# A change to a kernel

A Trainium2 kernel in raw Bass. Each change is traced through the code before it is run; then its result is given, and at the end why.

## The inputs

The reference program's inputs, by name, type and shape:

~~~text
x: float32 [3125, 128]
src: int32 [100000]
dst: int32 [100000]
edge_type_4: int32 [100000]
edge_weight: float32 [100000]
L0_gnn_W1w: float32 [128, 128]
L0_gnn_W1b: float32 [128]
L0_gnn_U1w: float32 [128, 128]
L0_gnn_U1b: float32 [128]
L0_gnn_W2w: float32 [128, 128]
L0_gnn_W2b: float32 [128]
L0_gnn_U2w: float32 [128, 128]
L0_gnn_U2b: float32 [128]
L0_gnn_W3w: float32 [128, 128]
L0_gnn_W3b: float32 [128]
L0_gnn_U3w: float32 [128, 128]
L0_gnn_U3b: float32 [128]
L0_gnn_bn_g: float32 [128]
L0_gnn_bn_b: float32 [128]
L0_gnn_m_w0: float32 [128, 128]
L0_gnn_m_b0: float32 [128]
L0_gnn_m_bng: float32 [128]
L0_gnn_m_bnb: float32 [128]
L0_gnn_m_w1: float32 [128, 128]
L0_gnn_m_b1: float32 [128]
L1_gnn_W: float32 [4, 128, 128]
L1_gnn_attn_src: float32 [4, 4, 32]
L1_gnn_attn_dst: float32 [4, 4, 32]
L1_gnn_bias: float32 [128]
L1_gnn_ln_gamma: float32 [128]
L1_gnn_ln_beta: float32 [128]
L2_gnn_q_w: float32 [128, 128]
L2_gnn_q_b: float32 [128]
L2_gnn_k_w: float32 [128, 128]
L2_gnn_v_w: float32 [128, 128]
L2_gnn_out_w: float32 [128, 128]
L2_gnn_out_b: float32 [128]
L2_gnn_g1: float32 [128]
L2_gnn_b1: float32 [128]
L2_gnn_lin1_w: float32 [512, 128]
L2_gnn_lin1_b: float32 [512]
L2_gnn_lin2_w: float32 [128, 512]
L2_gnn_lin2_b: float32 [128]
L2_gnn_g2: float32 [128]
L2_gnn_b2: float32 [128]
L3_gnn_Wm: float32 [257, 128]
L3_gnn_bm: float32 [128]
L3_gnn_W1: float32 [256, 128]
L3_gnn_b1: float32 [128]
L3_gnn_W2: float32 [128, 128]
L3_gnn_b2: float32 [128]
~~~

## The kernel

This version passes the check below. Parts that the changes do not touch are left out, as marked.

~~~python
from contextlib import ExitStack, contextmanager
import concourse.bass as bass
from concourse import mybir
F32 = mybir.dt.float32
F16 = mybir.dt.float16
BF16 = mybir.dt.bfloat16
I32 = mybir.dt.int32
ALU = mybir.AluOpType
ACT = mybir.ActivationFunctionType
AX = mybir.AxisListType
P = 128
N, D, E = 3125, 128, 100000
# ... lines 13 to 15 left out
HALF = 14
BODY = 2 * HALF
TURNS = 28
T = BODY * TURNS
EP = P * T
LAST = E - (P - 1) * T
assert EP >= E and 0 < LAST <= T
RING = 4
LOOPS = T // (RING * HALF)
AHEAD = RING * HALF
assert T == LOOPS * RING * HALF
GROUP = 3
SIZES = [3, 2, 3, 2]
PER_HALF = len(SIZES)
# ... lines 30 to 43 left out
assert (NB - 1) % TOGETHER == 0
BY_SCALAR = (0, 2, 4)
BY_VECTOR = tuple(n for n in range(PLACED) if n not in BY_SCALAR)
assert all(n < PLACED - HOT_LAG for n in BY_SCALAR)
assert PLACED % HOTS == 0 and GROUPS % DEEP == 0 and POOLED % TABS == 0 and sum(SIZES) + PER_HALF == HALF and N == 2 * HALF_N + 1
# ... lines 49 to 58 left out
assert N % ID_ROW == 0
# ... lines 60 to 79 left out
    eng.nop(nofuse=True)
# ... lines 81 to 127 left out
    m.arena = sb("arena", [P, ARENA])
# ... lines 129 to 144 left out
class Arena:
    def __init__(self, m):
        self.m, self.at = m, 0
    def __call__(self, *shape, dt=F32):
# ... lines 149 to 154 left out
        assert self.at <= ARENA, self.at
# ... lines 156 to 162 left out
def setup_phase(nc, m, I):
    with phase(nc, "setup_phase") as sem:
# ... lines 165 to 218 left out
        with nc.Block() as block:
# ... lines 220 to 366 left out
            def _(eng):
# ... lines 368 to 381 left out
                assert step(eng.tensor_copy(dstf, dst)) == S_DSTF
                assert step(eng.tensor_scalar(dst_c, dstf, float(-HALF_N), None, ALU.add)) == S_DSTC
# ... lines 384 to 389 left out
                assert step(eng.tensor_scalar(lane_i, lane_n, -1.0, 0.0, ALU.add, ALU.max)) == S_LANE
# ... lines 391 to 394 left out
                assert step(eng.tensor_tensor(whole, dstf[:, T - 1:T], prev_lastf, ALU.is_equal)) == S_WHOLE
# ... lines 396 to 452 left out
assert NB % BY == 0
# ... lines 454 to 456 left out
assert CLEARING < EARLY <= ZEROED and EARLY - 2 <= GROUPED
SMALL = len(COLUMNS) + 1 + len(ROWS) + 1 + 5 + 1
def grouped(g):
    first = (g // PER_HALF) * HALF + sum(SIZES[:g % PER_HALF]) + g % PER_HALF
    return list(range(first, first + SIZES[g % PER_HALF]))
# ... lines 462 to 465 left out
def layer0_edges(nc, m, I):
    with phase(nc, "layer0_edges") as sem:
# ... lines 468 to 484 left out
        assert A.at <= IDS_AT
        ps = m.psum
        sums = ps[:, 7, 0:GROUP * SLOT].rearrange("p (k c) -> p k c", c=SLOT)
        first = sem("lane_first_row")
# ... lines 489 to 512 left out
        with nc.Block() as block:
# ... lines 514 to 563 left out
            def _(eng):
                eng.indirect_dma_start(out=xr[1][:, HALF - 1, :], out_offset=None, in_=I["x"],
                                       in_offset=bass.IndirectOffsetOnAxis(ap=m.lane_first[:, 0:1], axis=0)).then_inc(first, 16)
# ... lines 567 to 591 left out
            def _(eng):
# ... lines 593 to 602 left out
                eng.wait_ge(first, 16)
# ... lines 604 to 768 left out
    def __init__(self, eng, sem, start=0):
        self.eng, self.sem, self.n = eng, sem, start
# ... lines 771 to 781 left out
    for step in range(len(CHUNKS) + len(stages) - 1):
# ... lines 783 to 785 left out
def layer0_nodes(nc, m, I):
    with phase(nc, "layer0_nodes") as sem:
# ... lines 788 to 790 left out
        assert len(agg) == TABS
# ... lines 792 to 841 left out
        with nc.Block() as block:
# ... lines 843 to 976 left out
            def _(eng):
# ... lines 978 to 997 left out
                    eng.tensor_tensor(rT[:, at:at + n], rT[:, at:at + n], m.xT[:, at:at + n], ALU.mult).then_inc(rx_made, 1)
                def moments(made, x, k):
                    at, n = REALCH[k]
                    eng.wait_ge(made, k + 1)
                    v.put(eng.bn_stats(st_b[:, k, :], x[:, at:at + n]))
                def norm(var, root, scaled, g, b):
                    v.wait()
                    eng.bn_aggr(mv_b, st_b).then_inc(var, 1)
                    eng.wait_ge(root, 1)
                    v.then(eng.reciprocal(sd_b, sd_b))
                    v.then(eng.tensor_tensor(scale, sd_b, c(g), ALU.mult))
                    v.then(eng.tensor_tensor(sd_b, mv_b[:, 0:1], scale, ALU.mult))
                    eng.tensor_tensor(shift, c(b), sd_b, ALU.subtract).then_inc(scaled, 1)
                    eng.wait_ge(scaled, 1)
                for k, (at, n) in enumerate(CHUNKS):
                    f, o, x, u = (t[:, at:at + n] for t in (fT, oT, m.xT, uT))
                    eng.wait_ge(f_made, k + 1)
                    v.then(eng.tensor_tensor(f, f, x, ALU.subtract))
                    v.then(eng.tensor_tensor(f, f, u, ALU.mult))
                    eng.tensor_tensor(o, f, x, ALU.add).then_inc(o_made, 1)
                    moments(o_made, oT, k)
                norm(var1, root1, scale1, "L0_gnn_bn_g", "L0_gnn_bn_b")
                for k in range(NCH):
                    moments(g_made, gT, k)
                norm(var2, root2, scale2, "L0_gnn_m_bng", "L0_gnn_m_bnb")
                def outputs(k):
                    b0, b1 = blocks(k)
                    eng.wait_ge(y_sum, k + 1)
                    eng.tensor_tensor(y[:, b0:b1, :], ps[:, 2 + k % 2, 0:CHUNKS[k][1]].rearrange("p (b f) -> p b f", f=D), m.xN[:, b0:b1, :], ALU.add).then_inc(y_made, 1)
                    eng.wait_ge(y_made, k + 1)
                    for b in range(b0, b1):
                        v.put(eng.bn_stats(st_n[:, b, :], y[:, b, :]))
                    v.wait()
                    for b in range(b0, b1):
                        v.put(eng.bn_aggr(mv_n[:, b, :], st_n[:, b, :]))
                    v.wait()
                    eng.engine_nop().then_inc(varn, 1)
                def norm_behind(k):
                    b0, b1 = blocks(k)
                    eng.wait_ge(rootn, k + 1)
                    v.then(eng.reciprocal(sd_n[:, b0:b1], sd_n[:, b0:b1]))
                    for b in range(b0, b1):
                        v.put(eng.tensor_scalar(m.xN[:, b, :], y[:, b, :], mv_n[:, b, 0:1], sd_n[:, b:b + 1], ALU.subtract, ALU.mult))
                    v.wait()
                    eng.engine_nop().then_inc(x_made, 1)
                def scores(k):
                    for b in range(*blocks(k)):
                        eng.wait_ge(tab_sum, b + 1)
                        if b >= TAB_TILES:
                            eng.wait_ge(stored[b % TAB_TILES], 16 * (b // TAB_TILES))
                        sc = ps[:, 6 + b % 2, 0:2 * RH]
                        eng.tensor_copy(own_scores[b % TAB_TILES], sc[:, 0:RH].rearrange("p (r h) -> p r h", h=H1)).then_inc(tab_e, 1)
                        eng.tensor_copy(ed[:, b, :], sc[:, RH:2 * RH]).then_inc(ed_made, 1)
                in_turns((outputs, None, norm_behind, None, scores))
class LoopSteps(Steps):
    def __init__(self, eng, sem, before):
        Steps.__init__(self, eng, sem)
        self.before = before
    def wait(self):
        self.eng.wait_ge(self.sem, self.before + self.n)
FLOOR = -1e28
COLS = HALF + 1
def maxima_step(eng, step, resets, e, fwd, top, gap):
    n = fwd.shape[1] * COLS
    def flat(t):
        return t.rearrange("p a t -> p (a t)")
    if step == 0:
        return eng.tensor_copy(e[:, :, 0:1], fwd[:, :, HALF:COLS])
    if step == 1:
        return eng.tensor_tensor_scan(flat(fwd), resets[:, 0:n], flat(e), -BIG, ALU.add, ALU.max)
    if step == 2:
        return eng.tensor_tensor_scan(flat(top)[:, ::-1], resets[:, 1:n + 1][:, ::-1], flat(fwd)[:, ::-1], -BIG, ALU.add, ALU.max)
# ... lines 1070 to 1075 stand in the diff
APART = HALF - DIRECT
MASKED1 = REL * APART
IN_PSUM = 6
WEIGHED1 = 2
def layer1_edges(nc, m, I):
    with phase(nc, "layer1_edges") as sem:
        A = Arena(m)
        states = A(2 * HALF * R1)
        rows = [states[:, h * HALF * R1:(h + 1) * HALF * R1].rearrange("p (t f) -> p t f", f=R1) for h in range(2)]
        ed_in = [A(HALF, RH) for _ in range(RING)]
        ed = [A(RH, COLS) for _ in range(2)]
        apart_sb = A(HALF - IN_PSUM, REL * D)
        apart = [apart_sb[:, t, :] if t < HALF - IN_PSUM else m.psum[:, 8 - HALF + t, :] for t in range(HALF)]
        feat = [A(HALF, HS) for _ in range(RING - 1)]
        W = HALF * HS
        feat.append(m.xT[:, 0:W].rearrange("p (t f) -> p t f", f=HS))
        e, fwd, *top = ([m.xT[:, W + k * RH * COLS:W + (k + 1) * RH * COLS].rearrange("p (a t) -> p a t", t=COLS) for k in range(4)]
                        + [A(RH, COLS) for _ in range(2)])
        gap = [A(RH, COLS) for _ in range(2)]
        ex = [m.psum[:, h, 0:RH * COLS].rearrange("p (a t) -> p a t", t=COLS) for h in range(2)]
        sums = [A(RH, COLS) for _ in range(2)]
        weight = [m.psum[:, h, RH * COLS:RH * COLS + APART * H1].rearrange("p (t a) -> p t a", a=H1) for h in range(2)]
        old = m.lane_end[:, 0:REL * D]
        keeps = [A(HALF) for _ in range(2)]
        all_keeps = [A(RH * COLS) for _ in range(RING)]
        resets = [A(RH * COLS + 1) for _ in range(2)]
        hot = [A(HALF, REL) for _ in range(2)]
        idx = [A(HALF, dt=I32) for _ in range(RING)]
        ed_first = A(RH)
        SUM, MAX = REL * D, REL * D + RH
        ed_landed, ed_first_in = [sem(f"dst_scores_landed{k}") for k in range(RING)], sem("first_scores_landed")
        begun, ed_turned = sem("buffers_begun"), sem("dst_scores_turned")
        all_kept = sem("keeps_spread")
        scored, weighed, summed = sem("score_steps"), sem("weight_steps"), sem("sum_steps")
        exped, hot_made, masked, filled = sem("exponentials"), sem("relations_staged"), sem("features_apart"), sem("state_columns_filled")
        direct, carried = sem("last_columns_apart"), sem("running_maxima_carried")
        marks, kept = sem("resets_staged"), sem("keeps_staged")
        staged = [sem(f"indices_staged{k}") for k in range(RING)]
        landed = [sem(f"features_landed{k}") for k in range(RING)]
        stored, rows_free = sem("states_stored"), sem("states_free")
        def nth(i, k):
            return i * RING + k
        def half(i, k):
            return (i + k // RING, k % RING)
        def sums_before(i, k):
            return i * (RING * SUMS1) + (k + 1) * SUMS1
        def weighed_before(i, k):
            return i * (RING * WEIGHED1) + (RING + k) * WEIGHED1
        def masked_before(i, k):
            return i * (RING * MASKED1) + (RING + k) * MASKED1
        def edges(i, k):
            return bass.ds(i * (RING * HALF) + k * HALF, HALF)
        def inner(t):
            return t[:, :, 1:COLS].rearrange("p a t -> p t a")
        with nc.Block() as block:
            @block.sync
            def _(eng):
                def load(i, k):
                    eng.dma_start(ed_in[k % RING], lanes(m.seg_dst)[:, edges(i, k), :]).then_inc(ed_landed[k % RING], 16)
                def turn(i, last):
                    for k in range(RING):
                        hold(eng, ed_turned, 2 * nth(i, k) + 2)
                        if not last:
                            load(i, k + RING)
                        hold(eng, summed, sums_before(i, k) + SUMS1)
                        hold(eng, filled, 2 * nth(i, k) + 4)
                        eng.dma_start(lanes(m.rows1)[:, edges(i, k), :], rows[k % 2]).then_inc(stored, 16)
                        hold(eng, stored, 16 * RING * i + 16 * k + 16)
                        eng.nop().then_inc(rows_free, 1)
                for k in range(RING):
                    load(0, k)
                with eng.Fori(0, LOOPS - 1) as i:
                    turn(i, False)
                turn(LOOPS - 1, True)
            @block.gpsimd
            def _(eng):
                eng.indirect_dma_start(out=ed_first, out_offset=None, in_=m.dst1,
                                       in_offset=bass.IndirectOffsetOnAxis(ap=m.lane_first[:, 0:1], axis=0)).then_inc(ed_first_in, 16)
                with eng.Fori(0, LOOPS) as i:
                    for k in range(RING):
                        hold(eng, staged[k], i + 1)
                        hold(eng, masked, masked_before(i, k) - (RING - 1) * MASKED1)
                        hold(eng, direct, DIRECT * (nth(i, k) + 1))
# ... lines 1159 to 1162 left out
            def _(eng):
# ... lines 1164 to 1175 left out
                def fill(k):
                    eng.activation(rows[k % 2][:, :, SUM:MAX], inner(sums[k % 2]), ACT.Copy).then_inc(filled, 1)
                    eng.activation(rows[k % 2][:, :, MAX:R1], inner(top[k]), ACT.Copy).then_inc(filled, 1)
# ... lines 1179 to 1192 left out
                def exponentials(i, k):
                    hold(eng, landed[k], 16 * HALF * (i + 1))
                    eng.activation(idx[k], m.src_rel[:, edges(i, RING + k)], ACT.Copy).then_inc(staged[k], 1)
                    hold(eng, scored, SCORES1 * nth(i, k) + SCORES1 + 1)
# ... lines 1197 to 1200 left out
                    stage_resets(*half(i, k + 2))
# ... lines 1202 to 1205 left out
                            eng.activation(apart[t][:, r * D:(r + 1) * D], feat[k][:, t, 0:D], ACT.Copy, scale=hot[k % 2][:, t, r:r + 1]).then_inc(masked, 1)
                def turn(i, last):
                    for k in range(RING):
                        eng.wait_ge(hot_made, nth(i, k) + 1)
                        eng.wait_ge(weighed, weighed_before(i, k) + 2)
                        set_apart(i, k, range(APART // 2))
                        if k + 1 < RING or not last:
                            exponentials(*half(i, k + 1))
                        set_apart(i, k, range(APART // 2, APART))
                        hold(eng, summed, sums_before(i, k))
                        if k + AHEAD1 < RING or not last:
                            spread_keeps(*half(i, k + AHEAD1))
                            hold(eng, scored, SCORES1 * nth(i, k + AHEAD1 - 1) + 2)
                            turn_scores(*half(i, k + AHEAD1), ed[(k + AHEAD1 - 1) % 2][:, :, HALF])
                        stage_keeps(*half(i, k + 1))
                        eng.wait_ge(rows_free, nth(i, k) + 1)
                        fill((k - 1) % RING)
                exponentials(0, 0)
                eng.wait_ge(scored, SCORES1 + 2)
                turn_scores(0, 2, ed[1][:, :, HALF])
                with eng.Fori(0, LOOPS - 1) as i:
                    turn(i, False)
                turn(LOOPS - 1, True)
                eng.wait_ge(summed, sums_before(LOOPS, 0))
                fill(RING - 1)
            @block.vector
            def _(eng):
                f = Steps(eng, begun)
                for keeps_of in all_keeps:
                    f.put(eng.memset(keeps_of, 0.0))
                for h in range(2):
                    f.put(eng.memset(resets[h], -BIG))
                    f.put(eng.memset(sums[h], 0.0))
                f.put(eng.memset(e[:, :, 0:1], -BIG))
                f.put(eng.memset(top[RING - 1], -BIG))
                eng.wait_ge(begun, 10)
                eng.engine_nop().then_inc(carried, 1)
                eng.engine_nop().then_inc(rows_free, 3)
                eng.engine_nop().then_inc(scored, 1)
                eng.engine_nop().then_inc(weighed, RING * WEIGHED1)
                eng.engine_nop().then_inc(summed, SUMS1)
                f.then(eng.memset(rows[1][:, HALF - 1, :], 0.0))
                def score(i, k, step):
                    now = e[:, :, 1:COLS]
                    eng.wait_ge(scored, SCORES1 * nth(i, k) + step + 1)
                    if step == 0:
                        eng.wait_ge(ed_turned, 2 * nth(i, k) + 2)
                        eng.wait_ge(all_kept, nth(i, k) + 1)
                        ed_cols = ed[k % 2].rearrange("p a t -> p (a t)")
                        ins = eng.tensor_tensor_scan(ed_cols, all_keeps[k], ed_cols, 0.0, ALU.mult, ALU.add)
                    elif step == 1:
                        eng.wait_ge(landed[k], 16 * HALF * (i + 1))
                        eng.wait_ge(marks, nth(i, k) + 1)
                        ins = eng.tensor_tensor(now, feat[k][:, :, D:HS].rearrange("p t a -> p a t"), ed[k % 2][:, :, 1:COLS], ALU.add)
                    elif step == 2:
                        ins = eng.scalar_tensor_tensor(out=now, in0=now, scalar=0.2, in1=now, op0=ALU.mult, op1=ALU.max)
                    else:
                        if step == 3:
                            eng.wait_ge(carried, nth(i, k) + 1)
                        ins = maxima_step(eng, step - 2, resets[k % 2], e, fwd, top[k], gap[k % 2])
                    ins.then_inc(scored, 1)
                def weigh(i, k, step):
                    if step == 0:
                        eng.wait_ge(exped, nth(i, k) + 1)
                        eng.tensor_reduce(weight[k % 2], ex[k % 2][:, :, 1:APART + 1].rearrange("p (r a) t -> p t a r", a=H1), AX.X, ALU.add).then_inc(weighed, 1)
                    else:
                        eng.wait_ge(weighed, weighed_before(i, k) + 1)
                        by_head = feat[k][:, 0:APART, 0:D].rearrange("p t (a d) -> p t a d", d=D1)
                        eng.tensor_tensor(by_head, by_head, spread(weight[k % 2], 3, [P, APART, H1, D1]), ALU.mult).then_inc(weighed, 1)
                def weigh_apart(i, k):
                    for t in range(APART, HALF):
                        ins = eng.tensor_tensor(apart[t].rearrange("p (r a d) -> p r a d", a=H1, d=D1),
# ... lines 1278 to 1284 stand in the diff
                    eng.wait_ge(rows_free, nth(i, k) + 2)
                    eng.wait_ge(kept, nth(i, k) + 1)
                    eng.wait_ge(all_kept, nth(i, k) + 1)
                    v.put(eng.tensor_tensor(old.rearrange("p (a d) -> p a d", d=D1), before[:, 0:SUM].rearrange("p (a d) -> p a d", d=D1),
# ... lines 1289 to 1294 stand in the diff
                            eng.wait_ge(masked, masked_before(i, k) + REL * (j + 1))
                        elif j == APART:
                            eng.wait_ge(direct, DIRECT * (RING + nth(i, k) + 1))
# ... lines 1298 to 1324 stand in the diff
def carry_sums(nc, m, states, chunks, heads):
    with phase(nc, f"carry_sums_{heads}") as sem:
        A = Arena(m)
        W, C, H, DH = chunks * P, chunks, heads, P // heads
        R = W + 2 * C * H
        wide = [A(3, P) for _ in range(C)]
        run = [A(3, P + 1) for _ in range(C)]
        ex = [A(2, P) for _ in range(C)]
        add = [A(2, P) for _ in range(C)]
        row = A(R)
        new_max = A(C * H)
        dm = A(2, C * H)
        part = A(W + C * H)
        ps = m.psum
        assert A.at <= KEPT_AT
        kept_in = m.arena[:, KEPT_AT:KEPT_AT + NB * D].rearrange("p (b f) -> p b f", f=D)
        bias = m.rows[:, ROWS.index("L1_gnn_bias"), :]
        row_in, fixed = sem("first_rows_landed"), sem("first_rows_fixed")
        vec = sem("vector_steps")
        wide_made, turned = sem("states_spread"), sem("states_turned")
        exps_of, exped = sem("exponents"), sem("exponentials")
        run_made, back = sem("lanes_summed"), sem("lane_sums_turned")
        merge_of, merge_exp = sem("merge_exponents"), sem("merge_exponentials")
        merged = sem("rows_merged")
        def head(k, t):
            return t.rearrange("p (a d) -> p a d", d=DH)[:, :, 0]
        with nc.Block() as block:
            @block.gpsimd
            def _(eng):
                eng.indirect_dma_start(out=row, out_offset=None, in_=states,
                                       in_offset=bass.IndirectOffsetOnAxis(ap=m.first_end[:, 0:1], axis=0)).then_inc(row_in, 16)
                eng.wait_ge(merged, 1)
                eng.indirect_dma_start(out=states, out_offset=bass.IndirectOffsetOnAxis(ap=m.first_fix[:, 0:1], axis=0),
                                       in_=row, in_offset=None).then_inc(fixed, 16)
                eng.wait_ge(fixed, 16)
            @block.tensor
            def _(eng):
                for c in range(C):
                    eng.wait_ge(wide_made, c + 1)
                    for k in range(3):
                        t = eng.transpose(ps[:, c, k * P:(k + 1) * P], wide[c][:, k, :], m.ident[:, :])
                    t.then_inc(turned, 1)
                for c in range(C):
                    eng.wait_ge(run_made, c + 1)
                    for k in range(3):
                        t = eng.transpose(ps[:, 4 + c, k * P:(k + 1) * P], run[c][:, k, 0:P], m.ident[:, :])
                    t.then_inc(back, 1)
            @block.scalar
            def _(eng):
                for c in range(C):
                    eng.wait_ge(exps_of, c + 1)
                    eng.activation(ex[c], ex[c], ACT.Exp).then_inc(exped, 1)
                eng.wait_ge(merge_of, 1)
                eng.activation(dm, dm, ACT.Exp).then_inc(merge_exp, 1)
            @block.vector
            def _(eng):
                v = Steps(eng, vec)
                end = m.lane_end
                for c in range(C):
                    v.put(eng.tensor_copy(wide[c][:, 0, :], end[:, c * P:(c + 1) * P]))
                    for k in range(2):
                        at = W + k * C * H + c * H
                        v.put(eng.tensor_copy(wide[c][:, 1 + k, :].rearrange("p (a d) -> p a d", d=DH), spread(end[:, at:at + H], 2, [P, H, DH])))
                    v.put(eng.memset(run[c][:, 0:2, 0:1], 0.0))
                    v.put(eng.memset(run[c][:, 2, 0:1], -BIG))
                    v.wait()
                    eng.engine_nop().then_inc(wide_made, 1)
                for c in range(C):
                    eng.wait_ge(turned, c + 1)
                    v.then(eng.tensor_tensor_scan(run[c][:, 2, 1:P + 1], m.whole_neg[:, :], ps[:, c, 2 * P:3 * P], -BIG, ALU.add, ALU.max))
                    v.put(eng.tensor_tensor(ex[c][:, 1, :], ps[:, c, 2 * P:3 * P], run[c][:, 2, 1:P + 1], ALU.subtract))
                    v.then(eng.tensor_tensor(ex[c][:, 0, :], run[c][:, 2, 0:P], m.whole_neg[:, :], ALU.add))
# ... lines 1397 to 1434 left out
def layer1_nodes(nc, m, I):
    with phase(nc, "layer1_nodes") as sem:
# ... lines 1437 to 1455 left out
        assert A.at <= KEPT_AT
# ... lines 1457 to 1616 left out
def layer2_edges(nc, m, I):
    with phase(nc, "layer2_edges") as sem:
# ... lines 1619 to 1640 left out
        exped, filled = sem("exponentials"), sem("state_columns_filled")
# ... lines 1642 to 1646 left out
        def nth(i, k):
            return i * RING + k
        def half(i, k):
            return (i + k // RING, k % RING)
        def edges(i, k):
            return bass.ds(i * (RING * HALF) + k * HALF, HALF)
        with nc.Block() as block:
            @block.sync
            def _(eng):
                def load(i, k):
                    eng.dma_start(q[k % RING], lanes(m.seg_rows)[:, edges(i, k), :]).then_inc(q_in[k % RING], 16)
                def turn(i, last):
                    for k in range(RING):
# ... lines 1660 to 1662 left out
                        hold(eng, sums_made, nth(i, k) + 2)
# ... lines 1664 to 1668 left out
                with eng.Fori(0, LOOPS - 1) as i:
                    turn(i, False)
                turn(LOOPS - 1, True)
            @block.gpsimd
            def _(eng):
                eng.indirect_dma_start(out=q[RING - 1][:, HALF - 1, :], out_offset=None, in_=m.query2,
                                       in_offset=bass.IndirectOffsetOnAxis(ap=m.lane_first[:, 0:1], axis=0)).then_inc(q_first, 16)
                with eng.Fori(0, LOOPS) as i:
                    for k in range(RING):
                        hold(eng, staged[k], i + 1)
                        hold(eng, free[k], i + 1)
                        for j in range(HALF):
                            eng.indirect_dma_start(out=kv[k][:, j, :], out_offset=None, in_=m.table2,
                                                   in_offset=bass.IndirectOffsetOnAxis(ap=idx[k][:, j:j + 1], axis=0)).then_inc(landed[k], 16)
            @block.scalar
            def _(eng):
                def stage_marks(k, at):
                    eng.activation(resets[k % 2][:, 0:H2 * COLS].rearrange("p (a t) -> p a t", t=COLS)[:, :, 1:COLS],
                                   spread(m.reset[:, at], 1, [P, H2, HALF]), ACT.Copy).then_inc(marks, 1)
                    eng.activation(all_keeps[k % 2][:, :, 1:COLS], spread(m.keep[:, at], 1, [P, D, HALF]), ACT.Copy).then_inc(marks, 1)
                for k in range(RING):
                    eng.activation(idx[k], m.src[:, k * HALF:(k + 1) * HALF], ACT.Copy).then_inc(staged[k], 1)
                def keep_query(i, k, before):
                    eng.activation(by_edge[:, 0, :], before, ACT.Copy).then_inc(last_kept, 1)
                    eng.wait_ge(q_in[k], 16 * i + 16)
                    eng.wait_ge(last_kept, i * RING + k + 1)
                    eng.activation(by_edge[:, 1:COLS, :], q[k], ACT.Copy).then_inc(in_psum, 1)
                eng.wait_ge(begun, 7)
                for k in range(2):
                    stage_marks(k, edges(0, k))
                eng.wait_ge(q_first, 16)
                keep_query(0, 0, q[RING - 1][:, HALF - 1, :])
                def turn(i, last):
                    for k in range(RING):
                        h = k % 2
                        hold(eng, landed[k], 16 * HALF * (i + 1))
                        eng.activation(idx[k], m.src[:, edges(i, RING + k)], ACT.Copy).then_inc(staged[k], 1)
                        hold(eng, scores_made, nth(i, k) + 2)
                        eng.activation(ex[h], gap[h], ACT.Exp, scale=-1.0).then_inc(exped, 1)
                        stage_marks(k, edges(i, k + 2))
                        if k + 1 < RING or not last:
                            keep_query(*half(i, k + 1), by_edge[:, HALF, :])
                        hold(eng, olds_made, nth(i, k) + 1)
                        eng.activation(keeps[h], m.keep[:, edges(i, k)], ACT.Copy).then_inc(kept, 1)
                        eng.wait_ge(rows_free, i * RING + k + 1)
                        eng.activation(rows[h][:, :, SUM:MAX], gap[h][:, :, 1:COLS].rearrange("p a t -> p t a"), ACT.Exp, scale=-1.0).then_inc(filled, 1)
                        eng.activation(rows[h][:, :, MAX:R2], top[h][:, :, 1:COLS].rearrange("p a t -> p t a"), ACT.Copy).then_inc(filled, 1)
                with eng.Fori(0, LOOPS - 1) as i:
                    turn(i, False)
                turn(LOOPS - 1, True)
            @block.vector
            def _(eng):
                f = Steps(eng, begun)
                for h in range(2):
                    f.put(eng.memset(resets[h], -BIG))
                    f.put(eng.memset(all_keeps[h], 0.0))
                f.put(eng.memset(fwd, -BIG))
                f.put(eng.memset(rows[1][:, HALF - 1, 0:MAX], 0.0))
                f.put(eng.memset(rows[1][:, HALF - 1, MAX:R2], -BIG))
                f.wait()
                for k in range(RING):
                    eng.engine_nop().then_inc(free[k], 1)
                eng.engine_nop().then_inc(rows_free, 2)
                eng.engine_nop().then_inc(scores_made, 1)
                eng.engine_nop().then_inc(olds_made, 1)
                eng.engine_nop().then_inc(sums_made, 1)
                def score(i, k, step):
                    if step:
                        eng.wait_ge(scored, step)
                    else:
                        hold(eng, scores_made, nth(i, k) + 1)
                        eng.sem_clear(scored)
                    if step == 0:
                        eng.wait_ge(in_psum, i * RING + k + 1)
                        eng.wait_ge(marks, 2 * RING * i + 2 * k + 2)
                        ins = eng.tensor_tensor_scan(query, all_keeps[k % 2].rearrange("p f t -> p (f t)"), query, 0.0, ALU.mult, ALU.add)
                    elif step == 1:
                        eng.wait_ge(landed[k], 16 * HALF * (i + 1))
                        ins = eng.tensor_tensor(prod, by_edge[:, 1:COLS, :], kv[k][:, :, 0:D], ALU.mult)
                    elif step == 2:
                        ins = eng.tensor_reduce(e[:, :, 1:COLS].rearrange("p a t -> p t a"), prod.rearrange("p t (a d) -> p t a d", d=D2), AX.X, ALU.add)
# ... lines 1750 to 1756 stand in the diff
                    row, before = rows[h], rows[1 - h][:, HALF - 1, :]
                    eng.wait_ge(exped, i * RING + k + 1)
                    eng.wait_ge(rows_free, i * RING + k + 1)
                    v.put(eng.tensor_tensor(row[:, :, 0:D].rearrange("p t (a d) -> p t a d", d=D2),
                                            kv[k][:, :, D:2 * D].rearrange("p t (a d) -> p t a d", d=D2),
                                            spread(ex[h][:, :, 1:COLS].rearrange("p a t -> p t a"), 3, [P, HALF, H2, D2]), ALU.mult))
                    v.put(eng.tensor_tensor(old[:, 0:SUM].rearrange("p (a d) -> p a d", d=D2), before[:, 0:SUM].rearrange("p (a d) -> p a d", d=D2),
                                            ex[h][:, :, 0:1].broadcast_to([P, H2, D2]), ALU.mult))
                    v.then(eng.tensor_tensor(old[:, SUM:MAX], before[:, SUM:MAX], ex[h][:, :, 0], ALU.mult))
                    eng.nop(nofuse=True).then_inc(free[k], 1)
                    eng.nop(nofuse=True).then_inc(olds_made, 1)
                    eng.wait_ge(kept, i * RING + k + 1)
                    eng.wait_ge(filled, 2 * RING * i + 2 * k + 2)
                    for j in range(HALF):
                        v.wait()
                        v.put(eng.scalar_tensor_tensor(out=row[:, j, 0:MAX], in0=row[:, j - 1, 0:MAX] if j else old, scalar=keeps[h][:, j:j + 1],
                                                       in1=row[:, j, 0:MAX], op0=ALU.mult, op1=ALU.add))
                        if scores and 2 <= j < 2 + SCORES2:
                            score(*half(i, k + 1), j - 2)
                    v.wait()
                    eng.nop(nofuse=True).then_inc(sums_made, 1)
                    assert v.n == SUMS2
                for step in range(SCORES2):
                    score(0, 0, step)
                with eng.Fori(0, LOOPS - 1) as i:
                    for k in range(RING):
                        add_up(i, k)
                for k in range(RING):
                    add_up(LOOPS - 1, k, scores=k + 1 < RING)
                f.then(eng.tensor_copy(m.lane_end[:, 0:R2], rows[1][:, HALF - 1, :]))
def layer2_nodes(nc, m, I):
    with phase(nc, "layer2_nodes") as sem:
        A = Arena(m)
        st = A(NB, R2)
        big = A(4 * NP)
        q, y = (big[:, j * NP:(j + 1) * NP].rearrange("p (b f) -> p b f", f=D) for j in range(2))
        aT, sT = (big[:, j * NP:(j + 1) * NP] for j in range(2, 4))
        kvn = A(NB, 2 * D)
        hid = [kvn[:, 8 * k:8 * k + 8, :].rearrange("p b f -> p (b f)").rearrange("p (j n) -> p j n", j=FF) for k in range(2)]
        out = kvn[:, 16:20, :].rearrange("p b f -> p (b f)").rearrange("p (a b f) -> p a b f", a=2, f=D)
        own = A(NB, H2)
        top = A(NB, H2)
        ex = A(2, NB * H2)
        den = A(NB, H2)
        st_b = A(len(REALCH), 6)
        mv_b = A(2)
        sd_b, scale, shift = A(1), A(1), A(1)
        st_n = A(NB, 6)
        mv_n = A(NB, 2)
        sd_n = A(NB)
        ps = m.psum
        SUM, MAX = D, D + H2
        aN = st[:, :, 0:D]
        bT = aT
        def c(name):
            k = COLUMNS.index(name)
            return m.cols[:, k:k + 1]
        NCH = len(CHUNKS)
        state_in = [sem(f"states_landed{k}") for k in range(NCH)]
        own_in = [sem(f"own_rows_landed{k}") for k in range(NCH)]
        vec = sem("vector_steps")
        expo, exped = sem("exponents"), sem("exponentials")
        a_made, a_t, a_k = sem("values_made"), sem("values_turned"), sem("values_kept")
        o_sum, s_made = sem("output_summed"), sem("sum_made")
        var1, root1, scale1, b_made = sem("variance1"), sem("root1"), sem("scale1"), sem("normed1")
        l1_sum, hid_made, leaky, l2_sum, s2_made = sem("hidden_summed"), sem("hidden_made"), sem("hidden_leaky"), sem("second_summed"), sem("sum2_made")
        var2, root2, scale2, b2_made = sem("variance2"), sem("root2"), sem("scale2"), sem("normed2")
        n_t, y_made = sem("normed_turned"), sem("y_made")
        varn, rootn, x_made = sem("node_variance"), sem("node_root"), sem("x_made")
        x_t, x_k = sem("x_turned"), sem("x_kept")
        t_sum, t_made = sem("table_summed"), sem("table_made")
        stored = [sem(f"table_stored{k}") for k in range(2)]
# ... lines 1829 to 2039 left out
def layer3_edges(nc, m, I):
    with phase(nc, "layer3_edges") as sem:
# ... lines 2042 to 2076 left out
        with nc.Block() as block:
# ... lines 2078 to 2171 left out
            def _(eng):
                def block_sums(g, n, first=False, last=False):
                    for p, part in enumerate(part_cols):
                        for c, w in CHOPS:
                            t = eng.matmul(found[:, c:c + w], part[:, bass.ds(g * (TOGETHER * D) + n * D, D)],
                                           hot_cols[:, bass.ds(g * (TOGETHER * BATCH) + n * BATCH + c, w)],
                                           start=(first and p == 0), stop=(last and n == TOGETHER and p == 2))
# ... lines 2179 to 2182 left out
                with eng.Fori(1, TURNS) as i:
                    eng.wait_ge(hot_made, i * NB - NB + 1)
                    block_sums(0, 0, first=True)
# ... lines 2186 to 2198 left out
            def _(eng):
# ... lines 2200 to 2218 left out
                def half(i, h, n, before, hots):
                    eng.wait_ge(scanned, 2 * i + h + 1)
                    eng.wait_ge(landed[h], 16 * before)
                    eng.wait_ge(scaled, 2 * i + h + 1)
                    eng.tensor_tensor(by_edge[:, 1:n + 1, :], feat[h][:, 0:n, :], by_edge[:, 1:n + 1, :], ALU.add).then_inc(summed, 1)
                    eng.tensor_copy(by_edge[:, 0, :], maxima[1 - h][:, :, HALF]).then_inc(carried, 1)
                    if n < HALF:
                        eng.wait_ge(turned, i + 1)
                        eng.wait_ge(vals_staged, i + 1)
                        for j in range(n, HALF):
                            s = h * HALF + j
                            eng.scalar_tensor_tensor(out=by_edge[:, j + 1, :], in0=m.edge_w[:, :], scalar=act_vals[:, s:s + 1],
                                                     in1=rows_found[:, j - n, :], op0=ALU.mult, op1=ALU.add).then_inc(found_summed, 1)
                    for hot_of in hots[:1]:
                        one_hot(*hot_of)
                    eng.wait_ge(spread_out[h], i + 1)
                    eng.wait_ge(carried, 2 * i + h + 1)
                    eng.wait_ge(summed, 2 * i + h + 2)
                    if n < HALF:
                        eng.wait_ge(found_summed, i * FOUND + 1)
                    eng.wait_ge(turned_back[h], i)
                    eng.tensor_tensor_scan(maxima[h].rearrange("p f t -> p (f t)"), resets[h].rearrange("p f t -> p (f t)"),
                                           msg, -BIG, ALU.add, ALU.max).then_inc(scanned, 1)
                    for hot_of in hots[1:]:
                        one_hot(*hot_of)
                EARLY = HALF - 1
                eng.wait_ge(ids_made, 1)
                half(0, 0, HALF, HALF, [(1, b) for b in range(EARLY)])
                split()
                half(0, 1, HALF, HALF, [(1, b) for b in range(EARLY, NB)])
                with eng.Fori(1, TURNS - 1) as i:
                    half(i, 0, HALF, i * HALF + HALF, [(i + 1, b) for b in range(EARLY)])
                    half(i, 1, HALF - FOUND, i * (HALF - FOUND) + HALF, [(i + 1, b) for b in range(EARLY, NB)])
                last = TURNS - 1
                half(last, 0, HALF, last * HALF + HALF, [])
                half(last, 1, HALF - FOUND, last * (HALF - FOUND) + HALF, [])
                eng.wait_ge(scanned, 2 * TURNS + 1)
                f.then(eng.tensor_copy(m.lane_end[:, 0:D], maxima[1][:, :, HALF]))
def layer3_nodes(nc, m, I, result):
    with phase(nc, "layer3_nodes") as sem:
# ... lines 2259 to 2279 left out
        with nc.Block() as block:
# ... lines 2281 to 2336 left out
            def _(eng):
# ... lines 2338 to 2346 left out
                def root(k):
                    first, last = blocks(k)
                    eng.wait_ge(varn, k + 1)
                    eng.activation(sd_n[:, first:last], mv_n[:, first:last, 1], ACT.Sqrt, bias=m.eps[:, 0:1]).then_inc(rootn, 1)
# ... lines 2351 to 2423 left out
    arrays, I, outs = {}, {}, []
# ... lines 2425 to 2427 left out
        I[name] = nc.dram_tensor(f"in_{name}_dram", a.shape, _mybir.dt.from_np(a.dtype), kind="ExternalInput").ap()
# ... lines 2429 to 2435 left out
~~~

## The check

Each version is built for the chip and then run in the instruction-level simulator with its race detector on. The run must end, and the outputs must be finite and agree with the reference within bounds. A version can fail by a data race, a semaphore race, a deadlock, NaN or inf, wrong values, a read of memory that it has not written, or a refusal by the build. The simulator fills memory that was never written with NaN and refuses most reads of bytes that still belong to an earlier tile.

## Change 1, to the kernel above

~~~diff
--- before.py
+++ after.py
@@ -1070,6 +1070,8 @@
     return eng.scalar_tensor_tensor(out=gap, in0=top, scalar=FLOOR, in1=e, op0=ALU.max, op1=ALU.subtract)
 SCORES1 = 3 + 3
 AHEAD1 = 3
+WEIGH_AT, SCORE_AT = 3, 7
+assert SCORE_AT + SCORES1 <= HALF
 OLD1 = 3
 SUMS1 = OLD1 + HALF
 DIRECT = 3
@@ -1278,7 +1280,7 @@
                                                 spread(feat[k][:, t, 0:D].rearrange("p (a d) -> p a d", d=D1), 1, [P, REL, H1, D1]),
                                                 spread(ex[k % 2][:, :, t + 1].rearrange("p (r a) -> p r a", a=H1), 3, [P, REL, H1, D1]), ALU.mult)
                         ins.then_inc(direct, 1)
-                def add_up(i, k, scores=True):
+                def add_up(i, k, scores=True, weighs=True, first=False):
                     v = LoopSteps(eng, summed, sums_before(i, k))
                     h = k % 2
                     row, before = rows[h], rows[1 - h][:, HALF - 1, :]
@@ -1289,6 +1291,8 @@
                                             ex[h][:, :, 0:1].broadcast_to([P, RH, D1]), ALU.mult))
                     v.wait()
                     v.then(eng.tensor_tensor(ex[h][:, :, 0], ex[h][:, :, 0], sums[1 - h][:, :, HALF], ALU.mult))
+                    if not first:
+                        eng.wait_ge(filled, 2 * nth(i, k))
                     v.put(eng.tensor_tensor_scan(sums[h].rearrange("p a t -> p (a t)"), all_keeps[k], ex[h].rearrange("p a t -> p (a t)"), 0.0, ALU.mult, ALU.add))
                     for j in range(HALF):
                         if j < APART:
@@ -1298,27 +1302,26 @@
                         v.wait()
                         v.put(eng.scalar_tensor_tensor(out=row[:, j, 0:SUM], in0=row[:, j - 1, 0:SUM] if j else old, scalar=keeps[h][:, j:j + 1],
                                                        in1=apart[j], op0=ALU.mult, op1=ALU.add))
-                        if scores and j < SCORES1:
-                            score(*half(i, k + 2), j)
                         if j == 1:
                             weigh_apart(i, k)
-                        if scores and j >= HALF - 2:
-                            weigh(*half(i, k + 2), j - (HALF - 2))
+                        if weighs and WEIGH_AT <= j < WEIGH_AT + WEIGHED1:
+                            weigh(*half(i, k + 1), j - WEIGH_AT)
+                        if scores and SCORE_AT <= j < SCORE_AT + SCORES1:
+                            score(*half(i, k + 2), j - SCORE_AT)
                     v.wait()
                     assert v.n == SUMS1
                 for k in range(2):
                     for step in range(SCORES1):
                         score(0, k, step)
-                for k in range(2):
-                    for step in range(WEIGHED1):
-                        weigh(0, k, step)
+                for step in range(WEIGHED1):
+                    weigh(0, 0, step)
                 for k in range(RING):
-                    add_up(0, k)
+                    add_up(0, k, first=k == 0)
                 with eng.Fori(1, LOOPS - 1) as i:
                     for k in range(RING):
                         add_up(i, k)
                 for k in range(RING):
-                    add_up(LOOPS - 1, k, scores=k + 2 < RING)
+                    add_up(LOOPS - 1, k, scores=k + 2 < RING, weighs=k + 1 < RING)
                 eng.wait_ge(filled, 2 * nth(LOOPS, 0) + 2)
                 f.then(eng.tensor_copy(m.lane_end[:, 0:R1], rows[1][:, HALF - 1, :]))
 KEPT_AT = ARENA - NB * D
@@ -1750,7 +1753,7 @@
                     else:
                         ins = maxima_step(eng, step - 3, resets[k % 2], e, fwd, top[k % 2], gap[k % 2])
                     ins.then_inc(scores_made if step == SCORES2 - 1 else scored, 1)
-                def add_up(i, k, scores=True):
+                def add_up(i, k, scores=True, weighs=True):
                     eng.sem_clear(summed)
                     v = Steps(eng, summed)
                     h = k % 2
~~~

### Trace

1. The diff, hunk by hunk.
 - Constants: `WEIGH_AT, SCORE_AT = 3, 7`, with an assert.
 - `add_up` in layer1 gains `weighs` and `first`.
 - A wait on `filled` is placed before the scan that writes `sums[h]`.
 - `score(*half(i, k + 2), ...)` moves from j 0..5 to j 7..12. `weigh` moves from edge group k+2 at j 12, 13 to group k+1 at j 3, 4. These touch `ed`, `e`, `fwd`, `top`, `gap`, `weight`, `feat` and `ex` (banks 0 and 1), with `scored` and `weighed`.
 - Prologue: only `weigh(0, 0, ...)`; `first=k == 0`; the epilogue has `weighs=k + 1 < RING`.
 - layer2: an unused `weighs=True`.

2. Constants. HALF = 14, DIRECT = 3, APART = 11, SCORES1 = 6, SUMS1 = 17, LOOPS = 784/56 = 14. The assert reads 7 + 6 = 13 <= 14 and holds. Scores occupy j 7..12, weighs j 3, 4. The puts on `summed` remain 3 + 14 = 17, so `assert v.n == SUMS1` holds; score and weigh use their own semaphores. The layer2 parameter is never read, so that hunk changes no instruction.

3. Does the numbering of `weighed` still agree? It starts at RING*WEIGHED1 = 8. `weigh(0,0)` needs `exped` 1, raises `weighed` to 9, waits for 9 and raises it to 10. Scalar's `weighed_before(0,0) + 2` is 10. In `add_up(0,0)`, j = 3 waits `exped` >= 2 and raises to 11; j = 4 waits for 11 (`weighed_before(0,1) + 1`) and reaches 12, which scalar turn 1 wants. At i = 1, k = 3, `half(1,4)` is (2,0), whose base is 16 + 8 = 24; groups 0..7 give 8 + 16 = 24. In the last turn k = 0, 1, 2 weigh groups 1, 2, 3, and scalar's exponentials are produced for those same groups. The counts agree.

4. Could the new `exped` wait in mid-sum deadlock? Trip (0,0): scalar waits `weighed` 10, sets apart t 0..4 (`APART // 2` = 5), then runs `exponentials(0,1)`, which needs `scored` >= 13. The prologue gives 1 + 12 = 13. Vector at j = 0..2 needs only t 0..2, so it reaches j = 3, and `exped` 2 arrives without any later vector step. Scalar then sets t 5..10, opening j = 5..10. Scalar next holds `scored` >= 6*2 + 2 = 14, which is `score(0,2,0)` at j = 7. Vector gets there because masks up to t 10 precede that hold. No cycle here.

5. Same question in a middle trip, nth = 5. Scalar's `exponentials(1,2)` for group 6 needs `scored` >= 43, meaning score of group 6 complete; that ran in `add_up` of group 4 at j = 12. The weigh of group 6 starts at j = 3 of group 5, behind masks t 0..3. Scalar's later hold is `scored` >= 6*7 + 2 = 44, the first score step of group 7, at j = 7 of group 5. It opens. In the last loop k = 0 and 1 score groups 2 and 3; scalar's `k + AHEAD1 < RING` holds only for k = 0 and asks for score step 0 of group 2, which exists.

6. Does `carried` arrive for `score(0,2,3)` at j = 10? It needs 3. The initial value is 1. The printed lines do not show the scalar increments; lines 1197 to 1200 in `exponentials` are left out. If each exponential call supplies one, calls (0,0) and (0,1) give 3. Moving score later cannot make that wait harder to meet.

7. Removed ordering: the old weigh of k+2 at the end of `add_up(k)` waited for scalar's turn k+1, which lies after `fill` in turn k. Is `sums[h]` now overwritten while scalar copies it? Turn n-1 performs `fill((k - 2) % RING)` relative to group n, reading `sums[n % 2]`, and leaves `filled` = 2n. The new wait before group n's scan is `2 * nth(i, k)` = 2n. For n = 1: 2, reached after turn 0 copies `sums[1]`. For n = 4: 8, after turn 3. For n = 0, nothing has read `sums[0]`, and its memset was covered by `begun` 10. The overwrite is ordered.

8. Can that wait hang? Turn n-1's fill needs `rows_free` >= n and the score step of group n+1, issued at j = 7 of `add_up(n-1)`. `rows_free` starts at 3. For turn 3 it needs 4, from sync storing group 0, which needs `filled` >= 4 after turn 1 and the first sum. Both precede. `add_up(0,2)` waits `rows_free` 4 also: group 0 must be stored; turn 1's fill follows `scored` >= 20, which is score step 0 of group 3 at j = 7 of group 1. It opens.

9. `top` has four buffers. Score of n+2 writes `top[(n+2) % 4]`, last read by fill of n-2 in turn n-1. Was that protected by the lost wait? The wait `filled` >= 2n stands earlier in the same `add_up`, before j = 7. At n = 0 `top[2]` has had no reader; `top[3]`, read in turn 0, is rewritten in group 1 after `filled` 2. Ordered.

10. `gap`, `ed`, `resets`. Score n+2 rewrites `gap[n % 2]`, read by the exponentials of n; `exped` n+1 was awaited by the weigh of n. `turn_scores` for n+3 writes `ed[(n+1) % 2]` after score step 0 of n+2; its last vector reader, score step 1 of n+1, completed in the earlier sum. `stage_resets(n+3)` follows `scored` through n+1, so `resets[(n+1) % 2]` is free.

11. PSUM banks. Exponentials of n+1 run in turn n. Assuming left-out lines write `ex[(n+1) % 2]` there, could vector be in that bank? They wait for score n+1 complete, at j = 12 of `add_up(n-1)`. By then its `ex` scan was awaited on `summed` and `weigh_apart` on `direct` at j = 11. Afterwards j = 13 reads bank 7 only. In `add_up(n)`, j 0..2 use `ex[n % 2]`, bank n % 2, and apart tiles in SBUF. The weigh enters bank (n+1) % 2 only after `exped`. The Trainium skill makes any two engines on one bank and quadrant a collision; here the waits separate them, so later scoring even tightens this.

12. `feat` lifetime. Gathers into `feat[k]` hold `masked` and `direct` of the previous use. Weigh n+1 changes `feat[(n+1) % 4]` columns t < 11 in place, before scalar masks them after `weighed`. `weigh_apart` reads t 11..13, unscaled, as before. The score reads D:HS, disjoint from 0:D.

13. `all_keeps[(n+3) % 4]` and `keeps` are rewritten only after `summed` shows group n-1 finished. `add_up` waits on `all_kept` and `kept` for its own group. The gather of (1,0), needed at j = 8 of `add_up(0,2)`, wants masks and direct columns of group 0, all done earlier.

14. Weighing: the counts, trip ends and both loop directions agree. The riskiest access is the scan's overwrite of `sums[h]` (and the later overwrite of `top`) against scalar's `fill`, whose old ordering disappeared; `eng.wait_ge(filled, 2 * nth(i, k))` closes both. Left-out scalar lines leave a small doubt. The forecast is that the version passes.

Verdict before the run: it passes the check (chance of passing: 89 in 100).

### Result

The version passed the check. It also gave the right result on a Trainium2 chip.

## Why change 1 passed

A near version failed with a data race:

~~~text
RaceCondition: Single-core race (core 0)
WRITE(arena) without proper synchronization with prior op READ(arena) which is Activation instruction #1667, but this WRITE is only synchronized with Activation instructions through #1666.
Prior Instruction I-4739 : ACT Activation wait:S[layer1_edges_states_free]>=R[Activation_tmp_4580] out=[dt.float32@arena_set+8128:[[35040, 128], [544, 14], [1, 16]]] in=[dt.float32@arena_set+27953:[[35040, 128], [1, 14], [15, 16]], 0, 1, 0] func=ActivationFunctionType.Copy  update:S[layer1_edges_state_columns_filled]++1
[cut]
~~~

From that version to this one:

~~~diff
--- before.py
+++ after.py
@@ -1281,5 +1281,5 @@
                                                 spread(ex[k % 2][:, :, t + 1].rearrange("p (r a) -> p r a", a=H1), 3, [P, REL, H1, D1]), ALU.mult)
                         ins.then_inc(direct, 1)
-                def add_up(i, k, scores=True, weighs=True):
+                def add_up(i, k, scores=True, weighs=True, first=False):
                     v = LoopSteps(eng, summed, sums_before(i, k))
                     h = k % 2
@@ -1292,4 +1292,6 @@
                     v.wait()
                     v.then(eng.tensor_tensor(ex[h][:, :, 0], ex[h][:, :, 0], sums[1 - h][:, :, HALF], ALU.mult))
+                    if not first:
+                        eng.wait_ge(filled, 2 * nth(i, k))
                     v.put(eng.tensor_tensor_scan(sums[h].rearrange("p a t -> p (a t)"), all_keeps[k], ex[h].rearrange("p a t -> p (a t)"), 0.0, ALU.mult, ALU.add))
                     for j in range(HALF):
@@ -1315,5 +1317,5 @@
                     weigh(0, 0, step)
                 for k in range(RING):
-                    add_up(0, k)
+                    add_up(0, k, first=k == 0)
                 with eng.Fori(1, LOOPS - 1) as i:
                     for k in range(RING):
~~~

The scan that writes `sums[h]` is the first write in `add_up` that could overtake the scalar engine's `fill`. It is issued before the `masked` wait at j = 0.

Formerly, `weigh` of group n+1 ended `add_up(n-1)`. It waited for exponentials issued in scalar turn n, after the fill of turn n-1. Now that weigh runs at j = 3 and 4 of group n, and the weigh in group n-1 waits only for exponentials issued in turn n-1, before that turn's fill. At n = 1, where the wait on `rows_free` is met by its initial 3, `eng.wait_ge(filled, 2 * nth(i, k))` restores the order (from n = 2 the `rows_free` wait, behind sync's hold on `filled`, gives it as well): turns 0 to n-1 give 2n increments, the last two from the fill reading `sums[n % 2]`.

The near version lacks this wait. Its message names an ACT Copy reading `[1, 14], [15, 16]` and updating `state_columns_filled`. Its output offset 8128 equals 14 * 544 + 512, the SUM columns of `rows[1]` if the arena starts at 0, so it reads `sums[1]`. The write is synchronised one activation short. The writer is cut off; it is likely the scan. The deciding rule comes from the code and the message: an overwrite must wait for the other engine's last read.

The trace in hindsight. The forecast was right. Step 7 decided it, with the count 2n; step 8 showed that the wait can be met, and the pass agrees. Step 11 has a false phrase: "j 0..2 use `ex[n % 2]`, bank n % 2, and apart tiles in SBUF". At j = 1 `weigh_apart` also writes `apart[11]` to `apart[13]`, PSUM banks 5, 6 and 7; scalar's masking reaches only banks 2 to 4 for t 8 to 10, so the conclusion stands. Step 14 credits the new wait for `top`, which the `masked` wait at j = 0 orders as well, since the masks of turn n follow the fill of turn n-1. Step 6 (`carried`) and step 11 (exponential writes) rested on left-out lines; the pass settles both doubts.

To carry over. When a cross-engine wait moves later in a software pipeline, list the overwrites it ordered implicitly. Check those issued before the next remaining wait against the other engine's last read, with the semaphore value counted for a general trip.
